# A change to a kernel

A Trainium2 kernel in raw Bass. Each change is traced through the code before it is run; then its result is given, and at the end why.

## The kernel

This version passes the check below. Parts that the changes do not touch are left out, as marked.

~~~python
import concourse.bass as bass
from concourse import mybir
from contextlib import ExitStack
FP32 = mybir.dt.float32
BF16 = mybir.dt.bfloat16
F16 = mybir.dt.float16
I32 = mybir.dt.int32
ALU = mybir.AluOpType
ACT = mybir.ActivationFunctionType
AX = mybir.AxisListType.X
RMAX = bass.bass_isa.ReduceOp.max
RADD = bass.bass_isa.ReduceOp.add
C = 96
KE = 4
H = 32
P = 128
TILE = 128
SUP = 4
ES = TILE * SUP
W = P - C
CH = 512
CT = CH // P
PARTS = 3
KR = PARTS * PARTS * KE
EPS = 1e-5
SPILL = 6
GT = 21
# ... lines 28 to 33 stand in the diff
        self.N, self.E = n, e
        self.NCH = -(-(n + W) // CH)
        self.NP = self.NCH * CH
        self.NT = self.NP // P
        self.SV = -(-e // ES)
        self.S = -(-self.SV // (2 * SPILL)) * 2 * SPILL
        self.EP = self.S * ES
# ... lines 41 to 48 stand in the diff
        self.sem, self.ahead = handle, ahead
    def start(self, engine):
        engine.sem_inc(self.sem, self.ahead)
    def at(self, item):
        return item + (1 + self.ahead)
class Turns:
# ... lines 55 to 57 left out
    def earlier(self, i, k, n):
        return i + (k - n) // self.unroll, (k - n) % self.unroll
    def absent(self, i, k):
        return isinstance(i, int) and not 0 <= self.unroll * i + k < self.count
    def run(self, engine, step, lag):
        for k in range(self.count + lag):
            step(k // self.unroll, k % self.unroll)
def gnn_kernel(nc, d, a, out):
    N, E, NP, NT, NCH, SV, S, EP, T = d.N, d.E, d.NP, d.NT, d.NCH, d.SV, d.S, d.EP, d.T
    NG, TD = d.NG, d.TD
    ctx = ExitStack()
    with ctx:
        ctx.enter_context(nc.allow_non_contiguous_dma(reason="short rows of node tables and parameters"))
        def sb(name, shape, dt=FP32):
            return ctx.enter_context(nc.sbuf_tensor(name, shape, dt))
        stage_sems = []
        def sem(name):
            stage_sems.append(nc.alloc_semaphore(name))
            return stage_sems[-1]
        def signal(name, ahead):
            return Signal(sem(name), ahead)
# ... lines 79 to 89 left out
        t_tab = dram("t_tab", (NP, H))
# ... lines 91 to 96 left out
        sT = sb("sT", [P, max(NP, (NT + 1) * (C + 1), 6 * S)])
        nf = sb("nf", [P, max(NP, T + NT * C)])
        src_i = sb("src_i", [P, T], I32)
        dstrel = sb("dstrel", [P, S, SUP])
        winid = sb("winid", [P, S])
        base_i = sb("base_i", [1, S], I32)
        ident = sb("ident", [P, P])
        iota_p = sb("iota_p", [P, P])
        iota_w = iota_p[:, 0:W]
# ... lines 106 to 113 left out
        zrow = sb("zrow", [1, C])
# ... lines 115 to 133 left out
        w1 = sb("w1", [C, 3, H])
        w2 = sb("w2", [H + 1, C])
        wc = sb("wc", [C + 1, H + 1])
        trep = sb("trep", [C, P])
        gbuf = sb("gbuf", [P, 4, SUP, C])
        idxb = sb("idxb", [P, 4, SUP], I32)
        lhs = sb("lhs", [P, 2, ES])
        rhs = sb("rhs", [P, 2, C])
        pre = sb("pre", [P, 2, SUP, C])
        msg = sb("msg", [P, 2, SUP, C + 1])
# ... lines 144 to 149 stand in the diff
        rk = x_flat[0:KR, 0:2 * ES].bitcast(BF16).rearrange("p (b s e) -> p b s e", b=2, e=ES)
        dstbc = x_flat[:, 0:2 * ES].bitcast(I32).rearrange("p (b e) -> p b e", e=ES)
        dst_i = nf[:, 0:T].bitcast(I32)
        sum_sq = nf[:, T:T + NT * C].rearrange("p (t c) -> p t c", c=C)
        nodes = Turns(NCH, 4, N // CH)
        NPC = 4 * nodes.loops
        AC = KE * EP // P // NPC
        araw = sT[:, 0:2 * AC].rearrange("p (b f) -> p b f", b=2)
        ares = sT[:, 2 * AC:6 * AC].rearrange("p (b f) -> p b f", b=4)
        parts = sT[:, 6 * AC:6 * AC + PARTS * 2 * AC].bitcast(BF16).rearrange("p (j b f) -> p j b f", j=PARTS, b=4)
# ... lines 160 to 191 left out
        dflat = dstrel[:, :, :].rearrange("p s t -> p (s t)")
# ... lines 193 to 202 left out
        with nc.Block() as block:
            @block.sync
            def _(sp):
                sp.dma_start(dst_i[:, :], a["dst"]).then_inc(l_dst, 16)
                sp.dma_start(we_f, a["W_edge"]).then_inc(l_we, 16)
                sp.dma_start(gbase_i[:, :], dst_tiles.rearrange("o (g e) -> o g e", e=GT * TILE)[:, :, 0]).then_inc(l_gb, 16)
                sp.dma_start(gt_i, dst_tiles.rearrange("o (g j e) -> j (o g) e", j=GT, e=TILE)[:, :, 0]).then_inc(l_gb, 16)
                for h in range(2):
                    sp.dma_start(x_all[:, h * NH:(h + 1) * NH, :], a["x"][:, h * NH:(h + 1) * NH, :]).then_inc(l_x[h], 16)
                sp.dma_start(src_i[:, :], a["src"]).then_inc(l_src, 16)
# ... lines 213 to 238 left out
            def _(g):
# ... lines 240 to 242 left out
                g.affine_select(out=ident[:, :], in_=ident[:, :], compare_op=ALU.not_equal, fill=1.0,
                                base=0, pattern=[[-1, P]], channel_multiplier=1).then_inc(c_pool, 1)
# ... lines 245 to 249 left out
                g.memset(zrow[:, :], 0.0).then_inc(c_pool, 1)
                g.memset(eps[:, :], EPS).then_inc(c_pool, 1)
                g.memset(msg[:, :, :, C:C + 1], 1.0).then_inc(c_pool, 1)
                g.memset(acc[:, 2:SUP, :], 0.0).then_inc(c_pool, 1)
# ... lines 254 to 259 left out
                g.memset(limits[:, 0:1], float(W - 1)).then_inc(c_pool, 1)
                g.memset(limits[:, 2:3], float(SLOT - 1)).then_inc(c_pool, 1)
                g.memset(limits[:, 4:5], float(P - 1)).then_inc(c_pool, 1)
                g.affine_select(out=rep_g, in_=rep_g, compare_op=ALU.is_ge, fill=0.0,
                                base=0, pattern=[[1, P]], channel_multiplier=-SLOT).then_inc(c_pool, 1)
                g.wait_ge(c_pool, 18)
                g.affine_select(out=rep_g, in_=rep_g, compare_op=ALU.is_ge, fill=0.0,
                                base=SLOT - 1, pattern=[[-1, P]], channel_multiplier=SLOT).then_inc(c_pool, 1)
                for h in range(2):
                    t = slice(h * NH, (h + 1) * NH)
                    g.wait_ge(mean_ok, h + 1)
                    g.tensor_tensor(x_all[:, t, :], x_all[:, t, :], mean[:, t].unsqueeze(2).to_broadcast([P, NH, C]),
                                    ALU.subtract).then_inc(centred, 1)
# ... lines 273 to 275 left out
            def _(pe):
# ... lines 277 to 286 left out
                pe.matmul(bank[0][:, 0:NG + 1], rep_g, gt_f, start=True, stop=True).then_inc(gb_mm, 1)
            @block.vector
            def _(dve):
# ... lines 290 to 314 left out
                dve.tensor_reduce(flag_f[:, 0:1], dflat, AX, ALU.max).then_inc(viol_ok, 1)
                dve.tensor_reduce(flag_f[:, 1:2], dflat, AX, ALU.min, negate=True).then_inc(viol_ok, 1)
                dve.wait_ge(l_gb, 32)
                dve.tensor_scalar(rep_g[0:1, :], rep_g[0:1, :], -1.0, None, ALU.add).then_inc(gb_ok, 1)
                dve.tensor_copy(gt_f[:, 0:NG], gt_i).then_inc(gb_ok, 1)
# ... lines 320 to 335 left out
                for h in range(2):
                    t = slice(h * NH, (h + 1) * NH)
                    dve.wait_ge(squared, h + 1)
                    dve.tensor_reduce(rstd[:, t], sum_sq[:, t, :], AX, ALU.add).then_inc(var_ok, 1)
# ... lines 340 to 387 left out
        def piece_part0(act, i, k):
# ... lines 389 to 393 left out
            act.activation(parts[:, 0, k, :], araw[:, k % 2, :], ACT.Copy).then_inc(split_0.sem, 1)
        def piece_rest1(g, i, k):
# ... lines 396 to 400 left out
            g.tensor_tensor(ares[:, k, :], araw[:, k % 2, :], parts[:, 0, k, :], ALU.subtract).then_inc(rest_1.sem, 1)
        def piece_part1(act, i, k):
# ... lines 403 to 405 left out
            act.activation(parts[:, 1, k, :], ares[:, k, :], ACT.Copy).then_inc(split_1.sem, 1)
        def piece_rest2(g, i, k):
# ... lines 408 to 411 left out
            g.tensor_tensor(ares[:, k, :], ares[:, k, :], parts[:, 1, k, :], ALU.subtract).then_inc(rest_2.sem, 1)
# ... lines 413 to 489 left out
        def node_stats(dve, i, k):
# ... lines 491 to 493 left out
            cols = min(CH, N - c * CH) if isinstance(i, int) else CH
# ... lines 495 to 511 left out
        with nc.Block() as block:
            @block.vector
            def _(dve):
                n_a.start(dve)
                n_b.start(dve)
                def step(i, k):
# ... lines 518 to 537 left out
            def _(g):
                rest_1.start(g)
                def step(i, k):
# ... lines 541 to 544 left out
            def _(pe):
                n_tr.start(pe)
                n_ab.start(pe)
                def step(i, k):
# ... lines 549 to 552 left out
            def _(act):
# ... lines 554 to 556 left out
                def step(i, k):
# ... lines 558 to 566 left out
            def _(sp):
                n_out.start(sp)
                o_split.start(sp)
                def step(i, k):
# ... lines 571 to 732 left out
        MT = 2 * SPILL
# ... lines 734 to 757 left out
        KW = HI * SLOT
        HB = KW // 2
        NE = d.NE
# ... lines 761 to 765 left out
        rel_e = x_flat[:, X1:X2].bitcast(BF16)[:, 0:NE * GT].rearrange("p (n j) -> p n j", j=GT)
# ... lines 767 to 776 left out
        NEB = (NE + 1) // 2
        dst_e = dflat[:, 0:TD].rearrange("p (g j) -> p g j", j=GT)
# ... lines 779 to 840 left out
        def load_window(sp, i, k):
            if msgs.absent(i, k):
                return
            base = sp.value_load(base_i[:, bass.ds(MT * i + k, 1)], min_val=0, max_val=N - 1)
# ... lines 845 to 914 left out
        def accumulate(dve, i, k):
# ... lines 916 to 919 left out
            dve.tensor_tensor(acc[:, :, :], acc[:, :, :], sq[:, k % 2, :, :], ALU.add).then_inc(m_acc.sem, 1)
# ... lines 921 to 943 left out
        def add_window(dve, i, k):
            if msgs.absent(i, k):
                return
            base = dve.value_load(base_i[:, bass.ds(MT * i + k, 1)], min_val=0, max_val=N - 1)
            dve.wait_ge(f_mm.sem, f_mm.at(MT * i + k))
            dve.wait_ge(s_add.sem, s_add.at(MT * i + k - 1))
            cols = sT[0:C + 1, bass.ds(base, W)]
            dve.tensor_tensor(cols, cols, ps_f(k), ALU.add).then_inc(s_add.sem, 1)
# ... lines 952 to 969 left out
        def early_onehots(dve, k):
# ... lines 971 to 977 left out
            dve.tensor_scalar(low_e[:, n % 2, :], iota_le, lows[:, e % 2, j:j + 1], None, ALU.is_equal).then_inc(n_oh, 1)
# ... lines 979 to 989 left out
        def early_keep(act, k, b):
# ... lines 991 to 997 left out
            act.activation(stage[:, b * (HI // 2):(b + 1) * (HI // 2), j * SLOT:(j + 1) * SLOT],
                           bank[7][:, 0:HB].rearrange("p (h s) -> p h s", s=SLOT), ACT.Copy).then_inc(n_ok, 1)
        def early_store(act, k):
# ... lines 1001 to 1004 left out
            act.wait_ge(n_ok, 2 * GT * (e + 1))
# ... lines 1006 to 1020 left out
        def general_pass(tag, messages):
# ... lines 1022 to 1042 left out
            with nc.Block() as block:
                @block.sync
                def _(sp):
# ... lines 1046 to 1049 left out
                    with sp.Fori(0, SV * SUP) as t:
                        sp.dma_start(y_is, a["src"][:, bass.ds(t, 1)]).then_inc(y_load[0], 16)
                        sp.dma_start(y_id, a["dst"][:, bass.ds(t, 1)]).then_inc(y_load[1], 16)
                        sp.dma_start(y_drow, a["dst_row"][:, bass.ds(t * TILE, TILE)].partition_broadcast(P)).then_inc(y_load[2], 16)
                        if messages:
                            for j in range(PARTS):
                                r = j * PARTS * KE
                                sp.dma_start(rk[r:r + PARTS * KE, 0, 0, 0:TILE],
                                             attr_rows[:, bass.ds(t * TILE, TILE)]).then_inc(y_load[3 + j], 16)
                        sp.wait_ge(y_scat, t * 16 + 16)
                        sp.sem_inc(turn, 1)
                    with sp.Fori(0, NT) as t:
                        sp.dma_start(y_gs, s_tab[bass.ds(t * P, P), :]).then_inc(z_load, 16)
# ... lines 1063 to 1065 left out
                def _(g):
# ... lines 1067 to 1074 left out
                    with g.Fori(0, SV * SUP) as t:
                        wait_loads(g, t)
                        g.sem_inc(turn, 1)
                        def gather_rows(j, to, tab, idx):
                            g.indirect_dma_start(to, None, tab[:, :],
                                                 bass.IndirectOffsetOnAxis(ap=idx, axis=0)).then_inc(y_gath[j], 16)
# ... lines 1081 to 1086 left out
                        g.indirect_dma_start(s_tab[:, :], bass.IndirectOffsetOnAxis(ap=y_iw, axis=0), y_gs, None).then_inc(y_scat, 16)
                @block.vector
                def _(dve):
# ... lines 1090 to 1118 left out
                    if not messages:
                        with dve.Fori(0, NT) as t:
                            dve.wait_ge(z_tr, t + 1)
                            node_cols = sT[0:H, bass.ds(t * P, P)]
                            dve.tensor_tensor(node_cols, node_cols, bank[0][0:H, 0:P], ALU.add).then_inc(z_copy, 1)
# ... lines 1124 to 1139 left out
                def _(act):
                    if messages:
                        with act.Fori(0, SV * SUP) as t:
# ... lines 1143 to 1148 left out
                            act.activation(sq[:, 0, 0, :], y_msg[:, 0:C], ACT.Square).then_inc(y_act, 1)
                        with act.Fori(0, NT) as t:
                            act.wait_ge(z_tr, t + 1)
                            act.activation(sT[0:C + 1, bass.ds(t * P, P)], bank[0][0:C + 1, 0:P],
                                           ACT.Copy).then_inc(z_copy, 1)
        windowed = nc.values_load(flag_i[:, :], min_val=0, max_val=1)
        m0 = sem("m0")
        with nc.If(windowed):
            with nc.Block() as block:
                @block.gpsimd
                def _(g):
                    g.iota(iota_e, [[1, KW]], base=0, channel_multiplier=0,
                           allow_small_or_imprecise_dtypes=True).then_inc(n_iota, 1)
                    def step(i, k):
                        gather(g, i, k)
                    msgs.run(g, step, 0)
                @block.sync
                def _(sp):
                    def step(i, k):
# ... lines 1168 to 1171 left out
                    msgs.run(sp, step, 0)
                @block.tensor
                def _(pe):
                    for x in (r_mm, m_mm, s_mm, f_mm):
                        x.start(pe)
                    pe.wait_ge(sel_ok, 1)
# ... lines 1178 to 1184 stand in the diff
                        edge_product(pe, i, k)
                        early_counts(pe, MT * i + k - 1, 1)
                        message_product(pe, *msgs.earlier(i, k, 1))
                        sum_edges(pe, *msgs.earlier(i, k, 2))
                        early_counts(pe, MT * i + k, 0)
                        fold_blocks(pe, *msgs.earlier(i, k, 4))
                    msgs.run(pe, step, 4)
                @block.scalar
                def _(act):
                    for x in (r_ok, m_ok, m_sq, d_ok):
                        x.start(act)
                    def step(i, k):
                        copy_indices(act, i, k)
                        edge_relu(act, *msgs.earlier(i, k, 2))
# ... lines 1199 to 1202 left out
                        square(act, *msgs.earlier(i, k, 3))
                        keep_blocks(act, *msgs.earlier(i, k, 4))
                    msgs.run(act, step, 4)
                    act.wait_ge(o_adj, 32 * NE)
                @block.vector
                def _(dve):
                    dve.memset(sT[:, 0:NP], 0.0).then_inc(m0, 1)
                    dve.memset(acc[:, :, :], 0.0).then_inc(m0, 1)
                    dve.tensor_reduce(sel, ident[:, :].rearrange("p (t w) -> p w t", w=W), AX, ALU.add).then_inc(sel_ok, 1)
                    dve.wait_ge(m0, 2)
                    dve.wait_ge(n_iota, 1)
                    dve.tensor_copy(iota_ke, iota_e).then_inc(n_rel, 1)
                    dve.wait_ge(n_rel, 1)
                    dve.tensor_copy(iota_le, iota_p[:, :])
# ... lines 1217 to 1223 stand in the diff
                    early_keys(dve, 0)
                    early_onehots(dve, 0)
                    for x in (ohT_ok, w_ok, m_pre, m_acc, s_add):
                        x.start(dve)
                    def step(i, k):
# ... lines 1229 to 1231 left out
                        add_window(dve, *msgs.earlier(i, k, 5))
                        add_gathered(dve, *msgs.earlier(i, k, 1))
                        early_keys(dve, MT * i + k + 1)
                        early_onehots(dve, MT * i + k + 1)
                        accumulate(dve, *msgs.earlier(i, k, 2))
                    msgs.run(dve, step, 5)
# ... lines 1238 to 1255 left out
        layer = Turns(NCH, 2)
# ... lines 1257 to 1260 left out
        p_deg = signal("p_deg", 2)
# ... lines 1262 to 1269 left out
        p_res = signal("p_res", 0)
        p_tr = signal("p_tr", 2)
        p_col = signal("p_col", 2)
        p_hid = signal("p_hid", 2)
        p_own = signal("p_own", 2)
        p_t = signal("p_t", 2)
        o_res = sem("o_res")
        o_zero = sem("o_zero")
        l_w5 = sem("l_w5")
# ... lines 1279 to 1287 stand in the diff
            return slice(c * CT, (c + 1) * CT)
# ... lines 1289 to 1295 stand in the diff
            return bank[6 + k][:, 0:CT * H].rearrange("p (t f) -> p t f", f=H)
        def layer_v1(act, i, k):
            if layer.absent(i, k):
# ... lines 1299 to 1304 left out
        def layer_v(dve, i, k):
            if layer.absent(i, k):
# ... lines 1307 to 1310 left out
            dve.scalar_tensor_tensor(lhs[0:C + 1, k, :], sT[0:C + 1, chunk(c)], smc[:, :], v1_sb[:, k, :],
                                     ALU.mult, ALU.add).then_inc(p_v.sem, 1)
        def layer_product(pe, i, k):
# ... lines 1314 to 1318 left out
            pe.wait_ge(p_deg.sem, p_deg.at(c - 2))
# ... lines 1320 to 1322 left out
        def layer_mean(dve, i, k):
# ... lines 1324 to 1328 left out
            dve.tensor_tensor(xs, xs, ps_mixed(k)[:, :, 0:C], ALU.add).then_inc(p_x1.sem, 1)
            dve.wait_ge(p_x1.sem, p_x1.at(c))
            dve.tensor_reduce(mean[:, cols(c)], xs, AX, ALU.add).then_inc(p_mean, 1)
            dve.wait_ge(p_mean, c * 2 + 1)
            dve.tensor_scalar(mean[:, cols(c)], mean[:, cols(c)], 1.0 / C, None, ALU.mult).then_inc(p_mean, 1)
        def layer_degree(act, i, k):
# ... lines 1335 to 1338 left out
            act.activation(sdeg[:, cols(c)].unsqueeze(2), ps_mixed(k)[:, :, C:C + 1], ACT.Sqrt,
                           bias=ones[:, 0:1]).then_inc(p_deg.sem, 1)
        def layer_centre(g, i, k):
# ... lines 1342 to 1345 left out
            g.tensor_tensor(h2_all[:, cols(c), :], x_all[:, cols(c), :],
                            mean[:, cols(c)].unsqueeze(2).to_broadcast([P, CT, C]), ALU.subtract).then_inc(p_c.sem, 1)
        def layer_square(act, i, k):
# ... lines 1349 to 1353 left out
            act.activation(sq[:, k, :, :], h2_all[:, cols(c), :], ACT.Square).then_inc(p_sq.sem, 1)
        def layer_variance(dve, i, k):
# ... lines 1356 to 1359 left out
            dve.tensor_reduce(rstd[:, cols(c)], sq[:, k, :, :], AX, ALU.add).then_inc(p_var.sem, 1)
        def layer_std(act, i, k):
# ... lines 1362 to 1365 left out
            act.activation(rstd[:, cols(c)], rstd[:, cols(c)], ACT.Sqrt, bias=eps[:, :], scale=1.0 / C).then_inc(p_std.sem, 1)
        def layer_h2(dve, i, k):
# ... lines 1368 to 1370 left out
            dve.wait_ge(p_deg.sem, p_deg.at(c))
            dve.wait_ge(p_std.sem, p_std.at(c))
            dve.reciprocal(dinv[:, cols(c)], sdeg[:, cols(c)])
            dve.reciprocal(rstd[:, cols(c)], rstd[:, cols(c)]).then_inc(p_rec.sem, 1)
# ... lines 1375 to 1378 left out
        def layer_rows(g, i, k):
# ... lines 1380 to 1386 left out
            g.tensor_copy(u_rows[:, k, :, C:C + 1], sdeg[:, cols(c)].unsqueeze(2)).then_inc(p_u.sem, 1)
            g.tensor_tensor(x_all[:, cols(c), :], x_all[:, cols(c), :], h2_all[:, cols(c), :], ALU.add).then_inc(p_res.sem, 1)
        def layer_turn(pe, i, k):
# ... lines 1390 to 1393 left out
            pe.wait_ge(p_col.sem, p_col.at(c - 2))
# ... lines 1395 to 1397 left out
        def layer_cols(act, i, k):
            if layer.absent(i, k):
# ... lines 1400 to 1402 left out
            act.wait_ge(p_hid.sem, p_hid.at(c - 2))
            act.activation(u_cols[k], bank[2 + k][0:C + 1, :], ACT.Copy).then_inc(p_col.sem, 1)
        def layer_hidden(pe, i, k):
            if layer.absent(i, k):
                return
            c = 2 * i + k
# ... lines 1409 to 1414 stand in the diff
            mine = tiles_of(c)
            pe.matmul(bank[6 + k][:, P:P + len(mine)], ones[0:1, :], dflat[0:1, mine.start:mine.stop],
                      start=True, stop=True).then_inc(p_hid.sem, 1)
        def layer_own(act, i, k):
            if layer.absent(i, k):
                return
# ... lines 1421 to 1426 stand in the diff
            c = 2 * i + k
            dve.wait_ge(p_hid.sem, p_hid.at(c))
            dve.wait_ge(p_res.sem, p_res.at(c))
            mine = tiles_of(c)
            tiles = slice(mine.start, mine.stop)
            hi, rest = hi_i[:, 0:len(mine)], t_rest[:, k, :, :]
            parts = [t3[:, cols(c), j * H:(j + 1) * H] for j in range(PARTS)]
            def after(n):
                dve.wait_ge(q_t, 8 * c + n)
            dve.tensor_copy(parts[0], ps_t(k)).then_inc(q_t, 1)
            dve.tensor_scalar(hi, src_i[:, tiles], 7, None, ALU.logical_shift_right).then_inc(q_t, 1)
            after(1)
            dve.tensor_tensor(rest, ps_t(k), parts[0], ALU.subtract).then_inc(q_t, 1)
            dve.tensor_scalar(src_i[:, tiles], src_i[:, tiles], P - 1, None, ALU.bitwise_and).then_inc(q_t, 1)
            after(3)
            dve.tensor_copy(parts[1], rest).then_inc(q_t, 1)
            dve.tensor_tensor(key_f[:, tiles], key_f[:, tiles], bank[6 + k][:, P:P + len(mine)], ALU.subtract).then_inc(q_t, 1)
            after(5)
            dve.tensor_tensor(parts[2], rest, parts[1], ALU.subtract).then_inc(q_t, 1)
            after(6)
            dve.scalar_tensor_tensor(key_f[:, tiles], hi, float(SLOT), key_f[:, tiles], ALU.mult, ALU.add).then_inc(q_t, 1)
            after(8)
            dve.tensor_copy(lo_f[:, tiles], src_i[:, tiles]).then_inc(p_t.sem, 1)
        def layer_store(sp, i, k):
            if layer.absent(i, k):
# ... lines 1452 to 1454 left out
            sp.dma_start(resid[:, cols(c), :], x_all[:, cols(c), :]).then_inc(o_res, 16)
        with nc.Block() as block:
            @block.sync
            def _(sp):
# ... lines 1459 to 1469 stand in the diff
                n = [0]
                def link(ins):
                    n[0] += 1
# ... lines 1473 to 1476 left out
                link(dve.tensor_reduce(col(TMP0), sT[0:C, 0:N], AX, ALU.add))
# ... lines 1478 to 1480 left out
                link(dve.scalar_tensor_tensor(col(TMP2), bank[7][0:C, 0:1], 1.0 / E, col(TMP1), ALU.mult, ALU.subtract))
# ... lines 1482 to 1488 left out
                dve.tensor_tensor(tm_l[:, C:C + 1], par[:, T_MSG:T_MSG + 1], col(TMP2), ALU.subtract).then_inc(q_lhs, 1)
# ... lines 1490 to 1499 left out
                def step(i, k):
# ... lines 1501 to 1507 left out
            def _(pe):
# ... lines 1509 to 1514 left out
                for j in range(3):
                    ins = pe.matmul(bank[5][0:C, 0:H], wgT[:, j, :], w1[:, j, :], start=(j == 0), stop=(j == 2))
                ins.then_inc(wc_mm, 1)
                for x in (p_mm, p_tr, p_hid):
                    x.start(pe)
                def step(i, k):
                    layer_product(pe, i, k)
                    layer_turn(pe, *layer.earlier(i, k, 4))
                    layer_hidden(pe, *layer.earlier(i, k, 6))
                layer.run(pe, step, 6)
            @block.scalar
            def _(act):
                act.wait_ge(q_row, 1)
                act.activation(aff[:, TMP3:TMP3 + 1], aff[:, TMP2:TMP2 + 1], ACT.Sqrt, bias=eps[0:C, :]).then_inc(q_std, 1)
# ... lines 1529 to 1535 stand in the diff
                    layer_square(act, *layer.earlier(i, k, 2))
                    layer_std(act, *layer.earlier(i, k, 3))
# ... lines 1538 to 1543 stand in the diff
                g.dma_start(wgT[:, :, :], a["W_gcn_T"].rearrange("(j p) c -> p j c", p=C)).then_inc(l_w5, 16)
                g.dma_start(w1[:, :, :], a["W1"].rearrange("(j p) h -> p j h", p=C)).then_inc(l_w5, 16)
                g.dma_start(w2[0:H, :], a["W2"]).then_inc(l_w5, 16)
                g.dma_start(w2[H:H + 1, :], a["b2"]).then_inc(l_w5, 16)
                g.dma_start(wc[C:C + 1, 0:H], a["b1"]).then_inc(l_w5, 16)
                g.wait_ge(l_w5, 16 * 5)
                def step(i, k):
                    layer_centre(g, i, k)
                    layer_rows(g, *layer.earlier(i, k, 2))
                layer.run(g, step, 2)
        end_stage()
        ND = d.ND
        AB = HI * P // 2
        N1 = NT * C // 2 + AB
        X6 = AB + 3 * HB
# ... lines 1559 to 1578 left out
        a_mm = sem("a_mm")
        a_ok = sem("a_ok")
# ... lines 1581 to 1583 left out
        w_add = sem("w_add")
        h_land = sem("h_land")
        h_mm = sem("h_mm")
        h_sum = sem("h_sum")
# ... lines 1588 to 1593 stand in the diff
            return psum[:, (n % 3) * 1024:(n % 3) * 1024 + 1024].rearrange("p (b f) -> p b f", b=2)[:, :, 0:HB]
        def edge_onehots(dve, n):
            col = d.late[n // GT] * GT + n % GT
            if n >= 3:
                dve.wait_ge(a_mm, n - 2)
            dve.tensor_scalar(o_key[:, n % 3, :], iota_k, key_f[:, col:col + 1], None, ALU.is_equal)
            dve.tensor_scalar(o_lo[:, n % 3, :], iota_l, lo_f[:, col:col + 1], None, ALU.is_equal).then_inc(e_oh, 1)
        def tile_counts(pe, n):
# ... lines 1602 to 1607 stand in the diff
            ins.then_inc(a_mm, 1)
        def keep_counts(act, n):
            w, j = n // GT, n % GT
            act.wait_ge(a_mm, n + 1)
            if j == 0 and w >= 2:
                act.wait_ge(b_mm, w - 1)
            act.activation(adj[w % 2][:, :, j * SLOT:(j + 1) * SLOT].rearrange("p (b h) s -> p b h s", b=2),
                           ps_a(n).rearrange("p b (h s) -> p b h s", s=SLOT), ACT.Copy).then_inc(a_ok, 1)
        def group_sums(pe, w, q):
            if q == 0:
                if w == 0:
                    pe.wait_ge(a_zero, 2)
                pe.wait_ge(a_ok, GT * (w + 1))
                if w >= 1:
                    pe.wait_ge(w_add, w)
# ... lines 1623 to 1638 left out
        def early_sums(pe, e, q):
            if q == 0:
                if e == 0:
                    pe.wait_ge(h_zero, 4)
                pe.wait_ge(h_land, 64 * (e + 1))
                if e >= 1:
                    pe.wait_ge(hw_add, e)
            for h in share(HI, 2 * GT, q):
                ins = pe.matmul(bank[7][:, 0:C], early_block(h), t3[:, h, :], start=(h == 0), stop=(h == HI - 1))
            if q == 2 * GT - 1:
                ins.then_inc(h_mm, 1)
        def sums_of(early):
            return (bank[7], 1, h_mm, h_sum, hw_mm, hw_add, d.early) if early else (bank[6], 0, b_mm, b_sum, w_mm, w_add, d.late)
        def group_parts(dve, n, early):
            ps, k, mm, summed, placed, added, groups = sums_of(early)
            g = groups[n]
            dve.wait_ge(mm, n + 1)
            dve.tensor_reduce(part[:, k, :], ps[:, 0:C].rearrange("p (i c) -> p c i", i=PARTS), AX, ALU.add).then_inc(summed, 1)
            dve.tensor_scalar(o_slot[:, k, :], iota_p[:, :], grel[:, g:g + 1], None, ALU.is_equal).then_inc(summed, 1)
        def group_place(pe, n, early):
# ... lines 1659 to 1673 stand in the diff
            with nc.Block() as block:
                @block.sync
                def _(sp):
                    for e in range(NE):
                        early_load(sp, e)
                @block.gpsimd
                def _(g):
                    g.iota(iota_f, [[1, KW]], base=0, channel_multiplier=0,
                           allow_small_or_imprecise_dtypes=True).then_inc(k_iota, 1)
                    for n, home in homes:
                        g.memset(home[:, n * QS // 2:n * QS // 2 + 1], 0.0).then_inc(h_zero, 1)
# ... lines 1685 to 1704 stand in the diff
                        keep_counts(act, n)
                @block.vector
                def _(dve):
                    dve.wait_ge(k_iota, 1)
# ... lines 1709 to 1726 stand in the diff
            y_tab = sem("y_tab")
            with nc.Block() as block:
                @block.vector
                def _(dve):
                    dve.tensor_tensor(t_all, t3[:, :, 0:H], t3[:, :, H:2 * H], ALU.add).then_inc(y_sum, 1)
                    dve.wait_ge(y_sum, 1)
                    dve.tensor_tensor(t_all, t_all, t3[:, :, 2 * H:3 * H], ALU.add).then_inc(y_sum, 1)
                @block.sync
                def _(sp):
                    sp.wait_ge(y_sum, 2)
                    sp.dma_start(t_tab.rearrange("(t p) f -> p t f", p=P), t_all).then_inc(y_tab, 16)
# ... lines 1738 to 1740 left out
        z_sb = g_flat[0:H + 1, 0:2 * CH].rearrange("p (b n) -> p b n", b=2)
# ... lines 1742 to 1744 left out
        l_res = [sem(f"l_res{q}") for q in range(NCH // RC)]
# ... lines 1746 to 1750 left out
        def final_relu(act, i, k):
# ... lines 1752 to 1755 left out
            act.activation(z_sb[:, k, :], sT[0:H + 1, chunk(c)], ACT.Relu).then_inc(f_zr.sem, 1)
# ... lines 1757 to 1779 left out
        def final_store(sp, i, k):
# ... lines 1781 to 1784 left out
            sp.dma_start(out[:, cols(c), :], o_sb[:, k, :, :]).then_inc(o_out[k], 16)
# ... lines 1786 to 1790 left out
        with nc.Block() as block:
            @block.tensor
            def _(pe):
                f_o.start(pe)
                def step(i, k):
# ... lines 1796 to 1798 left out
            def _(act):
                f_zr.start(act)
                def step(i, k):
# ... lines 1802 to 1804 left out
            def _(dve):
                f_out.start(dve)
                def step(i, k):
# ... lines 1808 to 1810 left out
            def _(sp):
# ... lines 1812 to 1815 left out
                def step(i, k):
# ... lines 1817 to 1867 left out
~~~

## The check

Each version is built for the chip and then run in the instruction-level simulator with its race detector on. The run must end, and the outputs must be finite and agree with the reference within bounds. A version can fail by a data race, a semaphore race, a deadlock, NaN or inf, wrong values, a read of memory that it has not written, or a refusal by the build. The simulator fills memory that was never written with NaN and refuses most reads of bytes that still belong to an earlier tile.

## Change 1, to the kernel above

~~~diff
--- before.py
+++ after.py
@@ -28,6 +28,8 @@
 SLOT = 6
 QS = GT * SLOT
 EARLY = 26
+TAIL = 42
+TR = 4
 NEG = -1e30
 class Dims:
     def __init__(self, n, e):
@@ -41,8 +43,12 @@
         self.T = self.S * SUP
         self.NG = -(-self.SV * SUP // GT)
         self.TD = GT * self.NG
-        self.early = [g for g in range(4, self.NG, 5)][:self.SV // EARLY]
-        self.late = [g for g in range(self.NG) if g not in self.early]
+        self.counted = self.NG - TAIL
+        self.early = [g for g in range(3, self.counted, 4)][:self.SV // EARLY]
+        self.late = [g for g in range(self.counted) if g not in self.early]
+        self.first = self.counted * GT // SUP
+        assert self.counted * GT % SUP == 0
+        self.NTB = self.SV - self.first
         self.NE, self.ND = len(self.early), len(self.late)
 class Signal:
     def __init__(self, handle, ahead):
@@ -144,6 +150,7 @@
         sq = sb("sq", [P, 2, SUP, C])
         acc = sb("acc", [P, SUP, C])
         oh = sb("oh", [P, 4, SUP, W])
+        wide_rows = sb("wide_rows", [P, 2, SUP, H])
         psum = ctx.enter_context(nc.psum_tensor("psum", [P, 8 * 512], FP32))
         bank = [psum[:, i * 512:(i + 1) * 512] for i in range(8)]
         x_flat = x_all[:, :, :].rearrange("p t c -> p (t c)")
@@ -1178,7 +1185,7 @@
                     for b in range(2):
                         gs = d.early[b * NEB:(b + 1) * NEB]
                         ins = pe.matmul(bank[6 + b][:, 0:len(gs) * GT].rearrange("p (n j) -> p n j", j=GT), ones[0:1, :],
-                                        dst_e[0:1, gs[0]:gs[-1] + 1:5, :], start=True, stop=True)
+                                        dst_e[0:1, gs[0]:gs[-1] + 1:4, :], start=True, stop=True)
                     ins.then_inc(n_first, 1)
                     pe.wait_ge(n_rel, 2)
                     def step(i, k):
@@ -1217,7 +1224,7 @@
                     dve.wait_ge(n_first, 1)
                     for b in range(2):
                         gs = d.early[b * NEB:(b + 1) * NEB]
-                        ins = dve.tensor_tensor(rel_e[:, b * NEB:b * NEB + len(gs), :], dst_e[:, gs[0]:gs[-1] + 1:5, :],
+                        ins = dve.tensor_tensor(rel_e[:, b * NEB:b * NEB + len(gs), :], dst_e[:, gs[0]:gs[-1] + 1:4, :],
                                                 bank[6 + b][:, 0:len(gs) * GT].rearrange("p (n j) -> p n j", j=GT), ALU.subtract)
                     ins.then_inc(n_rel, 1)
                     dve.wait_ge(n_rel, 2)
@@ -1279,9 +1286,13 @@
         wc_mm = sem("wc_mm")
         t3 = nf[:, 0:NT * C // 2].bitcast(BF16).rearrange("p (t f) -> p t f", f=C)
         t_rest = pre[:, :, :, 0:H]
-        KP = -(-TD // NCH)
-        key_f = dflat[:, 0:TD]
-        lo_f = src_i[:, 0:TD].bitcast(FP32)
+        TK = GT * d.counted
+        KP = -(-TK // NCH)
+        key_f = dflat[:, 0:TK]
+        lo_f = src_i[:, 0:TK].bitcast(FP32)
+        t_row = wide_rows
+        p_row = signal("p_row", 2)
+        o_t = [sem("o_t0"), sem("o_t1")]
         hi_i = rhs[:, :, :].rearrange("p b c -> p (b c)")[:, 0:KP].bitcast(I32)
         q_t = sem("q_t")
         def cols(c):
@@ -1289,7 +1300,7 @@
         def chunk(c):
             return slice(c * CH, (c + 1) * CH)
         def tiles_of(c):
-            return range(c * KP, min((c + 1) * KP, TD))
+            return range(c * KP, min((c + 1) * KP, TK))
         def ps_mixed(k):
             return bank[k][:, 0:CT * (C + 1)].rearrange("p (t f) -> p t f", f=C + 1)
         def ps_t(k):
@@ -1409,6 +1420,7 @@
             pe.wait_ge(p_col.sem, p_col.at(c))
             pe.wait_ge(p_own.sem, p_own.at(c - 2))
             pe.wait_ge(p_t.sem, p_t.at(c - 2))
+            pe.wait_ge(p_row.sem, p_row.at(c - 2))
             pe.matmul(bank[4 + k][0:H + 1, :], wc[:, :], u_cols[k], start=True, stop=True)
             for t in range(CT):
                 pe.matmul(ps_t(k)[:, t, :], u_cols[k][0:C, t * P:(t + 1) * P], wc[0:C, 0:H], start=True, stop=True)
@@ -1421,6 +1433,20 @@
             c = 2 * i + k
             act.wait_ge(p_hid.sem, p_hid.at(c))
             act.activation(sT[0:H + 1, chunk(c)], bank[4 + k][0:H + 1, :], ACT.Copy).then_inc(p_own.sem, 1)
+        def layer_row(act, i, k):
+            if layer.absent(i, k):
+                return
+            c = 2 * i + k
+            act.wait_ge(p_hid.sem, p_hid.at(c))
+            if c >= 2:
+                act.wait_ge(o_t[k], 16 * i)
+            act.activation(t_row[:, k, :, :], ps_t(k), ACT.Copy).then_inc(p_row.sem, 1)
+        def layer_row_store(sp, i, k):
+            if layer.absent(i, k):
+                return
+            c = 2 * i + k
+            sp.wait_ge(p_row.sem, p_row.at(c))
+            sp.dma_start(t_tab.rearrange("(t p) f -> p t f", p=P)[:, cols(c), :], t_row[:, k, :, :]).then_inc(o_t[k], 16)
         def layer_t(dve, i, k):
             if layer.absent(i, k):
                 return
@@ -1459,11 +1485,15 @@
                 sp.dma_start(x_all[:, :, :], a["x"]).then_inc(l_x2, 16)
                 def step(i, k):
                     layer_store(sp, i, k)
-                layer.run(sp, step, 0)
+                    layer_row_store(sp, *layer.earlier(i, k, 4))
+                layer.run(sp, step, 4)
                 sp.wait_ge(p_t.sem, p_t.at(NCH - 1))
                 pad = N // P * (C // 2)
                 sp.dma_start(nf[N % P:N % P + 1, pad:pad + C // 2], zrow[:, 0:C // 2]).then_inc(o_zero, 16)
-                sp.wait_ge(o_zero, 16)
+                for k in range(2):
+                    sp.wait_ge(o_t[k], 16 * ((NCH + 1 - k) // 2))
+                sp.dma_start(t_tab[N:N + 1, :], zrow[:, 0:H]).then_inc(o_zero, 16)
+                sp.wait_ge(o_zero, 32)
                 sp.wait_ge(o_res, 16 * NCH)
             @block.vector
             def _(dve):
@@ -1529,7 +1559,7 @@
                 act.wait_ge(wc_mm, 1)
                 act.activation(wc[0:C, 0:H], bank[5][0:C, 0:H], ACT.Copy)
                 act.activation(wc[:, H:H + 1], ident[0:C + 1, C:C + 1], ACT.Copy)
-                for x in (p_deg, p_col, p_own):
+                for x in (p_deg, p_col, p_own, p_row):
                     x.start(act)
                 def step(i, k):
                     layer_v1(act, i, k)
@@ -1538,6 +1568,7 @@
                     layer_degree(act, *layer.earlier(i, k, 1))
                     layer_cols(act, *layer.earlier(i, k, 5))
                     layer_own(act, *layer.earlier(i, k, 7))
+                    layer_row(act, *layer.earlier(i, k, 7))
                 layer.run(act, step, 7)
             @block.gpsimd
             def _(g):
@@ -1588,6 +1619,57 @@
         hw_mm = sem("hw_mm")
         hw_add = sem("hw_add")
         BJ = 7
+        NTB = d.NTB
+        TSTEP = ND * GT // NTB
+        g_rows = sq[:, :, :, :].rearrange("p b t c -> p (b t c)")[:, 0:TR * SUP * H].rearrange("p (b t c) -> p b t c", b=TR, t=SUP)
+        o_tail = oh[:, 2:4, :, :]
+        t_land = [sem(f"t_land{k}") for k in range(TR)]
+        t_oh = sem("t_oh")
+        t_mm = sem("t_mm")
+        t_add = sem("t_add")
+        def tails_added(n):
+            return min(NTB, max(0, -(-(n - 3) // TSTEP)))
+        def late_added(n):
+            return min(ND, max(0, (n - 6) // GT - 1))
+        def early_added(n):
+            return min(NE, max(0, (n - 13) // (3 * GT)))
+        def ps_tail(b):
+            return bank[2 * (b * TSTEP % 3)][0:H, HB:HB + W]
+        def tail_gather(g, b):
+            if b >= TR:
+                g.wait_ge(t_mm, b - TR + 1)
+            first = (d.first + b) * SUP
+            for t in range(SUP):
+                g.indirect_dma_start(g_rows[:, b % TR, t, :], None, t_tab[:, :],
+                                     bass.IndirectOffsetOnAxis(ap=src_i[:, first + t:first + t + 1], axis=0)).then_inc(t_land[b % TR], 16)
+        def tail_onehot(dve, b):
+            if b >= 2:
+                dve.wait_ge(t_mm, b - 1)
+            dve.tensor_tensor(o_tail[:, b % 2, :, :], iota_w.unsqueeze(1).to_broadcast([P, SUP, W]),
+                              dstrel[:, d.first + b, :].unsqueeze(2).to_broadcast([P, SUP, W]),
+                              ALU.is_equal).then_inc(t_oh, 1)
+        def tail_product(pe, b):
+            n = b * TSTEP
+            pe.wait_ge(t_oh, b + 1)
+            pe.wait_ge(t_land[b % TR], 16 * SUP * (b // TR + 1))
+            if n >= 3:
+                pe.wait_ge(a_ok, n - 2)
+            for t in range(SUP):
+                ins = pe.matmul(ps_tail(b), g_rows[:, b % TR, t, :], o_tail[:, b % 2, t, :], start=(t == 0), stop=(t == SUP - 1))
+            ins.then_inc(t_mm, 1)
+        def tail_add(dve, b):
+            n = b * TSTEP + 3
+            base = dve.value_load(base_i[:, d.first + b:d.first + b + 1], min_val=0, max_val=N - 1)
+            dve.wait_ge(t_mm, b + 1)
+            dve.wait_ge(a_mm, b * TSTEP + 1)
+            if b >= 1:
+                dve.wait_ge(t_add, b)
+            if late_added(n):
+                dve.wait_ge(w_add, late_added(n))
+            if early_added(n):
+                dve.wait_ge(hw_add, early_added(n))
+            nodes_of = sT[0:H, bass.ds(base, W)]
+            dve.tensor_tensor(nodes_of, nodes_of, ps_tail(b), ALU.add).then_inc(t_add, 1)
         def share(n, steps, q):
             return range(n * q // steps, n * (q + 1) // steps)
         def ps_a(n):
@@ -1602,6 +1684,8 @@
             pe.wait_ge(e_oh, n + 1)
             if n >= 3:
                 pe.wait_ge(a_ok, n - 2)
+                if tails_added(n):
+                    pe.wait_ge(t_add, tails_added(n))
             for b in range(2):
                 ins = pe.matmul(ps_a(n)[:, b, :], o_lo[:, n % 3, :], o_key[:, n % 3, b * HB:(b + 1) * HB],
                                 start=True, stop=True)
@@ -1659,15 +1743,18 @@
             ps, k, mm, summed, placed, added, groups = sums_of(early)
             pe.wait_ge(summed, 2 * n + 2)
             pe.matmul(ps[0:H, P:2 * P], part[:, k, :], o_slot[:, k, :], start=True, stop=True).then_inc(placed, 1)
-        def group_add(dve, n, early, others):
+        def group_add(dve, n, early, at):
             ps, k, mm, summed, placed, added, groups = sums_of(early)
             g = groups[n]
             base = dve.value_load(gbase_i[:, g:g + 1], min_val=0, max_val=N - 1)
             dve.wait_ge(placed, n + 1)
             if n >= 1:
                 dve.wait_ge(added, n)
+            others = late_added(at) if early else early_added(at)
             if others >= 1:
                 dve.wait_ge(w_add if early else hw_add, others)
+            if tails_added(at):
+                dve.wait_ge(t_add, tails_added(at))
             nodes_of = sT[0:H, bass.ds(base, P)]
             dve.tensor_tensor(nodes_of, nodes_of, ps[0:H, P:2 * P], ALU.add).then_inc(added, 1)
         with nc.If(windowed):
@@ -1685,20 +1772,25 @@
                     g.memset(adj[0][:, :, QS:P], 0.0).then_inc(a_zero, 1)
                     g.wait_ge(k_v, 1)
                     g.memset(adj[1][:, :, QS:P], 0.0).then_inc(a_zero, 1)
+                    for b in range(NTB):
+                        tail_gather(g, b)
                 @block.tensor
                 def _(pe):
                     for w in range(ND + 2):
                         for j in range(GT):
                             if w < ND:
-                                tile_counts(pe, w * GT + j)
+                                n = w * GT + j
+                                if n % TSTEP == 0 and n // TSTEP < NTB:
+                                    tail_product(pe, n // TSTEP)
+                                tile_counts(pe, n)
                             if w >= 2 and j == 3:
                                 group_place(pe, w - 2, False)
                             if 1 <= w <= ND and j >= BJ:
                                 group_sums(pe, w - 1, j - BJ)
-                            if w % 4 >= 2 and w // 4 < NE:
-                                early_sums(pe, w // 4, (w % 4 - 2) * GT + j)
-                            if w % 4 == 0 and 1 <= w // 4 <= NE and j == 10:
-                                group_place(pe, w // 4 - 1, True)
+                            if w % 3 >= 1 and w // 3 < NE:
+                                early_sums(pe, w // 3, (w % 3 - 1) * GT + j)
+                            if w % 3 == 0 and 1 <= w // 3 <= NE and j == 10:
+                                group_place(pe, w // 3 - 1, True)
                 @block.scalar
                 def _(act):
                     for n in range(ND * GT):
@@ -1709,18 +1801,24 @@
                     dve.tensor_copy(iota_k, iota_f).then_inc(k_v, 1)
                     dve.tensor_copy(iota_l, iota_p[:, :]).then_inc(k_v, 1)
                     dve.wait_ge(k_v, 2)
+                    tail_onehot(dve, 0)
                     for w in range(ND + 2):
                         for j in range(GT):
+                            n = w * GT + j
                             if w < ND:
-                                edge_onehots(dve, w * GT + j)
+                                edge_onehots(dve, n)
+                            if (n + 5) % TSTEP == 0 and (n + 5) // TSTEP < NTB:
+                                tail_onehot(dve, (n + 5) // TSTEP)
                             if w >= 2 and j == 2:
                                 group_parts(dve, w - 2, False)
                             if w >= 2 and j == 6:
-                                group_add(dve, w - 2, False, min(max(0, (w - 1) // 4), NE))
-                            if w % 4 == 0 and 1 <= w // 4 <= NE and j == 9:
-                                group_parts(dve, w // 4 - 1, True)
-                            if w % 4 == 0 and 1 <= w // 4 <= NE and j == 13:
-                                group_add(dve, w // 4 - 1, True, w - 1)
+                                group_add(dve, w - 2, False, n)
+                            if w % 3 == 0 and 1 <= w // 3 <= NE and j == 9:
+                                group_parts(dve, w // 3 - 1, True)
+                            if w % 3 == 0 and 1 <= w // 3 <= NE and j == 13:
+                                group_add(dve, w // 3 - 1, True, n)
+                            if n >= 3 and (n - 3) % TSTEP == 0 and (n - 3) // TSTEP < NTB:
+                                tail_add(dve, (n - 3) // TSTEP)
         with nc.Else():
             t_all = x_flat[:, 0:NT * H].rearrange("p (t f) -> p t f", f=H)
             y_sum = sem("y_sum")
~~~

### Trace

1. The diff, in order.
- Constants `TAIL`, `TR`. `Dims` splits groups into counted and tail, sets early groups every fourth, and adds `first` and `NTB`.
- New SBUF `wide_rows`.
- Stride 5 becomes 4 in the `dst_e` matmul and subtraction.
- `key_f`, `lo_f` and `tiles_of` stop at `TK`. `p_row` and `o_t` are new.
- `layer_hidden` waits `p_row`; `layer_row` reads bank 6+k; `layer_row_store` writes `t_tab`; row N is zeroed.
- Late stage: `g_rows` in `sq`, `o_tail` in `oh`, semaphores `t_land`, `t_oh`, `t_mm`, `t_add`, and the gather, onehot, product and add of a tail.
- `tile_counts` and `group_add` wait `t_add`; the period of early sums changes from 4 to 3.

2. Indices. `first * SUP` equals `counted * GT`, by the assert. `layer_t` rewrites `src_i` and `dflat` only below `TK = GT * counted`. Tail gathers and onehots read from `d.first * SUP` upward, so they find original source ids and relative destinations. The stride 4 matches `range(3, self.counted, 4)`. The two index changes agree.

3. Space. `wide_rows` adds 2*4*32*4 = 1024 bytes per partition. `g_rows` takes 4*4*32 = 512 floats of the 768 in `sq`. The full total cannot be formed, and growth is small. Whether another late-stage view shares `sq` or `oh` is in left-out lines.

4. Row stores. Can `layer_row` overwrite a buffer that is still being stored? For c=0 and 1 there is no earlier store. For c=2 (i=1, k=0) it waits `o_t[0] >= 16`, which is the store of c=0. In general `16 * i` counts all i earlier stores of that k, with one in flight per semaphore. The end waits 16*((NCH+1)//2) and 16*(NCH//2), the exact totals, before row N is zeroed. `o_zero` 32 is the sum of both zero writes. Closed.

5. PSUM reuse in the layer stage. `p_row` starts 2 ahead, and `p_row.at(c - 2)` is c+1, so bank 6+k is rewritten only after row c-2 is copied. `layer_row` on ScalarE and `layer_t` on VectorE both wait only `p_hid` and both read bank 6+k. The Trainium skill's PSUM page counts read against read as a collision in one bank and quadrant. Two reads do not alter bytes, so this is a weaker ground for a race than a write; it stays open as a second concern.

6. Tail gather. b=0..3 fill four slots. b=4 waits `t_mm >= 1`, the product of b=0. Four gathers raise `t_land` by 64, and the product waits `16 * SUP * (b // TR + 1)`: 64 for b=0, 128 for b=4. The slot is reused only after its product, so waves do not mix. `t_tab` is complete before the block. This closes.

7. Onehots. b=0 is issued before the loop. Later b is issued at n = b*TSTEP-5, with `t_mm >= b-1` freeing the slot of b-2. The product of b precedes `tile_counts(b*TSTEP)`. DVE reaches the onehot without needing that product, provided TSTEP is at least 5. The actual sizes are not printed, so TSTEP itself cannot be fixed. No cycle appears under that condition.

8. Adds into `sT`. `late_added(n)` at n=48 is 42//21-1 = 1: the first late add sits at w=2, j=6, n=48. `early_added(76)` is 63//63 = 1, matching w=3, j=13. Both are inclusive, and `tail_add` stands last in the iteration. `group_add` needs the tails issued before its iteration. `tails_added(n)` is the ceiling of (n-3)/TSTEP, which counts exactly the b with b*TSTEP+3 < n. The chain over `sT` is ordered.

9. The bank of a tail sum. `ps_tail(b)` is `bank[2 * (b * TSTEP % 3)][0:H, HB:HB + W]`. That is the first bank of `ps_a(b*TSTEP)`, at columns beyond HB. Is the DVE read kept apart from PE writes into this bank? `tile_counts(b*TSTEP)` is covered by `dve.wait_ge(a_mm, b * TSTEP + 1)`. The next tile in the same pair of banks is n = b*TSTEP+3.

10. Trip b=0. At n=3 PE issues `tile_counts(3)`, writing banks 0 and 1. It waits `e_oh >= 4`, `a_ok >= 1`, and `tails_added(3)` = ceiling(0) = 0, so no `t_add` wait is emitted. On DVE at n=3, `edge_onehots(dve, 3)` raises `e_oh` to 4, and only after it comes `tail_add(dve, 0)`, reading bank 0, partitions 0-31. Its own waits are `t_mm >= 1` and `a_mm >= 1`. Nothing makes matmul 3 wait for that read, or the read for matmul 3.

11. Middle trip b=4, taking TSTEP as T. At n=4T+3, `tails_added` is ceiling(4T/T) = 4, meaning tails 0 to 3. Tail 4 uses the bank that this tile writes, because (4T+3)%3 equals 4T%3. The wait is one short here too. The last tail has the same relation if its n lies below ND*GT. The wait of `tile_counts(n+1)` includes it, but that comes one tile late.

12. Could another edge close it? `a_ok >= n-2` comes from ScalarE after `keep_counts(b*TSTEP)`, and ScalarE waits `a_mm`, not `t_add`. `e_oh` is raised before `tail_add`, so DVE queue order gives nothing. The columns differ, 0:HB against HB:HB+W, but the PSUM page requires separation by bank and quadrant, not by address. The output of `o_lo` spans the quadrant of partitions 0-31.

13. Weighing. The unordered PE write against the DVE read in one bank recurs for every tail whose third following tile exists, whatever TSTEP is. The read-read overlap in steps 5 and 9 (`keep_counts` beside `tail_add`) ranks below it. Values stay right if only bytes are compared, which is the chance left for a pass. The forecast is a PSUM bank conflict, first met at tile 3 against tail 0.

Verdict before the run: it fails with a data race (chance of passing: 27 in 100).

### Result

The version failed with a data race.

~~~text
PsumBankConflict: PSUM bank conflict (core 0): DVE READ(psum) and the earlier Activation READ(psum) both use PSUM bank 6, partitions 0-31, and nothing orders them: the earlier instruction is Activation instruction #8244 and engine DVE is only synchronized with Activation instructions through #8240.
Prior Instruction I-99835 : ACT Activation wait:S[p_hid]>=3 out=[dt.float32@wide_rows_set:[[256, 128], [1, 128]]] in=[dt.float32@psum_set+3072:[[4096, 128], [1, 128]], 0, 1, 0] func=ActivationFunctionType.Copy  update:S[p_row]++1
Current Instruction I-98451 : DVE TensorCopy wait:S[p_res]>=1 out=[dt.bfloat16@nf_set:[[25728, 128], [96, 4], [1, 32]]] in=[dt.float32@psum_set+3072:[[4096, 128], [1, 128]]]  update:S[q_t]++1
~~~

## Trying a fix

Step 5 holds: at `p_hid` 3, chunk 0, `layer_row` (#8244) and `layer_t` read bank 6 unordered; DVE knows Activation only through #8240. A `p_row` wait supplies the order. Steps 10 and 13 name the same slip around `tail_add`, mended with `a_ok` and `t_add` counts.

~~~diff
--- before.py
+++ after.py
@@ -1453,4 +1453,5 @@
             c = 2 * i + k
             dve.wait_ge(p_hid.sem, p_hid.at(c))
+            dve.wait_ge(p_row.sem, p_row.at(c))
             dve.wait_ge(p_res.sem, p_res.at(c))
             mine = tiles_of(c)
@@ -1662,5 +1663,5 @@
             base = dve.value_load(base_i[:, d.first + b:d.first + b + 1], min_val=0, max_val=N - 1)
             dve.wait_ge(t_mm, b + 1)
-            dve.wait_ge(a_mm, b * TSTEP + 1)
+            dve.wait_ge(a_ok, b * TSTEP + 1)
             if b >= 1:
                 dve.wait_ge(t_add, b)
@@ -1685,6 +1686,6 @@
             if n >= 3:
                 pe.wait_ge(a_ok, n - 2)
-                if tails_added(n):
-                    pe.wait_ge(t_add, tails_added(n))
+                if tails_added(n + 1):
+                    pe.wait_ge(t_add, tails_added(n + 1))
             for b in range(2):
                 ins = pe.matmul(ps_a(n)[:, b, :], o_lo[:, n % 3, :], o_key[:, n % 3, b * HB:(b + 1) * HB],
~~~

`layer_t` follows the row copy; `tail_add` follows `keep_counts` and precedes the third next tile. `layer_row` does not need `layer_t` of its chunk, and `e_oh` for that tile is raised before `tail_add`, so no cycle appears with TSTEP of at least 5. Left-out step orders and left-out views sharing `sq` or `oh` could still hide a second fault. A pass is more likely than not. Chance of passing: 77 in 100.

The patched version passed the check.

The check passes with all three hunks together; the patched version was not run on a chip. The `p_row` wait cures the reported overlap by real ordering. It also holds the VectorE shift into `hi`, which reads no PSUM, behind the row copy and so behind the `o_t[k]` wait. No run tested the two late-stage hunks alone. The forecast's doubts about step orders and shared views rested on left-out lines.

## Why change 1 failed

The deciding rule is in the message and on the Trainium skill's PSUM page: two engines may not use one bank and quadrant at once, reads against reads included. In the late stage `keep_counts` was the only printed reader of the banks of `ps_a`, and `a_ok` did the same. A chip would be harmed when the reads coincide: the same page measured `PSUM_COLLISION` and wrong data for ScalarE-read with VectorE-read.

The trace in hindsight. The outcome was reached by the wrong main cause: steps 10 and 13 chose tile 3 against tail 0, while the reported pair is the one step 5 found and step 13 ranked second.

Step 5, "Two reads do not alter bytes, so this is a weaker ground for a race than a write", is false: the PSUM page says colliding reads return wrong data. Step 13, "first met at tile 3 against tail 0", is false: the first is c=0, bank 6. Its ranking of the read-read overlap below the write fails for the same reason as step 5, and its "Values stay right if only bytes are compared" does not hold on a chip, where a collision at disjoint columns also gives wrong data. Step 5's "both wait only `p_hid`" is false as well: `layer_t` also waits `p_res`, and `layer_row` waits `o_t[k]` from c=2 on, though neither wait orders the two reads. Step 13 also cites step 9 for `keep_counts` beside `tail_add`, which step 9 does not examine.

The second fault stands in the failing code, though its run stopped at the first: `tails_added(3)` is 0. The patched version lacks it, since `tile_counts(3)` now waits `t_add` for `tails_added(4)`, which is 1. There `a_ok` also replaces `a_mm` for `tail_add`, which removes a third unordered pair: the read of `keep_counts` on ScalarE beside the read of `tail_add` in the same bank.

To carry over. When a change adds a reader of a PSUM bank, check that it is ordered with every read and write that another engine makes in the same bank and quadrant, and not only with the matmul that filled it, since ScalarE and VectorE reads of one bank and quadrant collide too.
